# A change to a kernel

A Trainium2 kernel in raw Bass. Each change is traced through the code before it is run; then its result is given, and at the end why.

## The inputs

From the reference program:

~~~python
kernel_name = 'mk_perceiver_d1_seqx_r4_85c551'
~~~

The reference program's inputs, by name, type and shape:

~~~text
x: float32 [64, 32, 256]
ctx_1024: float32 [64, 257, 256]
L0_xattn_Wq: float32 [256, 256]
L0_xattn_bq: float32 [256]
L0_xattn_Wk: float32 [256, 256]
L0_xattn_bk: float32 [256]
L0_xattn_Wv: float32 [256, 256]
L0_xattn_bv: float32 [256]
L0_attn_Wq: float32 [256, 256]
L0_attn_bq: float32 [256]
L0_attn_Wk: float32 [256, 256]
L0_attn_bk: float32 [256]
L0_attn_Wv: float32 [256, 256]
L0_attn_bv: float32 [256]
L0_attn_Wo: float32 [256, 256]
L0_attn_bo: float32 [256]
L0_ffn_gate_W: float32 [256, 8]
L0_ffn_W1: float32 [8, 256, 512]
L0_ffn_b1: float32 [8, 512]
L0_ffn_W2: float32 [8, 512, 256]
L0_ffn_b2: float32 [8, 256]
~~~

## The kernel

This version passes the check below. Parts that the changes do not touch are left out, as marked.

~~~python
from contextlib import ExitStack
import numpy as np
import concourse.bass as bass
from concourse import mybir
ALU = mybir.AluOpType
ACT = mybir.ActivationFunctionType
AX = mybir.AxisListType
F32 = mybir.dt.float32
BF16 = mybir.dt.bfloat16
I32 = mybir.dt.int32
U32 = mybir.dt.uint32
P = 128
B, T, D = 64, 32, 256
S = 257
H, DH = 16, 16
E, HID = 8, 512
N = B * T
GB = P // T
G = N // P
DC = D // P
SK = (S - 1) // P
HC = P // DH
HQ = P // T
TOP = 2
TILES = (N * TOP - E) // P + E
LOOK = 8
# ... lines 27 to 32 stand in the diff
LN_EPS = 1e-5
MASKED = -1e30
C_IDENT = 0
# ... lines 36 to 41 left out
C_TOKEN = C_FIRST + E
C_TILE = C_TOKEN + TOP * 2
C_FULL = C_TILE + TABLE
C_EARLIER = C_FULL + N // P
C_UP_TO = C_EARLIER + P
C_END = C_UP_TO + E * E
# ... lines 48 to 68 left out
    slots = np.zeros((SLOTS, 3), np.int32)
# ... lines 70 to 72 left out
class Group:
    def __init__(self, i, c):
        self.i, self.c, self.p = i, c, c % 2
    def count(self, before=0):
        return self.i * 2 + (self.c + 1 - before)
    def visits(self):
        return self.i + (self.c // 2 + 1)
    def index(self):
        return self.i * 2 + self.c
class Tile:
    def __init__(self, i, c):
        self.i, self.c, self.pair, self.ring, self.slot = i, c, c % 2, c % RING, c % LOOK
    def index(self):
        return self.i * LOOK + self.c
    def count(self, before=0):
        return self.i * LOOK + (self.c + 1 - before)
# ... lines 89 to 92 left out
    def pair_visits(self, before=0):
        return self.i * (LOOK // 2) + (self.c // 2 + 1 - before)
    def ahead(self, n):
# ... lines 96 to 104 stand in the diff
            step(t, *(t.ahead(k) for k in (1, 2, RING)))
    for n in range(whole * LOOK, TILES):
        t = Tile(n // LOOK, n % LOOK)
        step(t, *(t.ahead(k) if n + k < TILES else None for k in (1, 2, RING)))
def wait(engine, semaphore, value):
    if not (isinstance(value, int) and value <= 0):
        engine.wait_ge(semaphore, value)
def pipeline(engine, slot):
    def groups(i, u, known):
        return [Group(i, u - lag) if not known or 0 <= 2 * i + u - lag < G else None for lag in (0, 1, 2, 3, -1)]
    for t in range(4):
        slot(*groups(t // 2, t % 2, True))
# ... lines 117 to 128 stand in the diff
        engine.sem_inc(passed, 1)
def perceiver_layer(nc, x, ctx, consts, slots_init, xWq, xbq, xWk, xbk, xWvT, xbv, WqT, bq, WkT, bk, WvT, bv, WoT, bo,
# ... lines 131 to 133 left out
    with ExitStack() as stack:
        slots = nc.dram_tensor("slots", (SLOTS, 3), I32, kind="Internal").ap()
        choice_rows = nc.dram_tensor("choice_rows", (TOP * N + SLOTS, D), F32, kind="Internal").ap()
        normed_rows = nc.dram_tensor("normed_rows", (N + P, D), F32, kind="Internal").ap()
        def sb(name, shape, dt=F32):
            return stack.enter_context(nc.sbuf_tensor(name, shape, dt))
        def ps(name, shape=(P, 512), dt=F32):
            return stack.enter_context(nc.psum_tensor(name, list(shape), dt))
        def sem(name):
            return stack.enter_context(nc.semaphore(name))
        cst = sb("cst", [P, C_END])
        ident = cst[:, C_IDENT:C_IDENT + P]
# ... lines 146 to 167 left out
        ctx_in = sb("ctx_in", [P, 2, GB, SK, D])
# ... lines 169 to 194 left out
        k_heads = sb("k_heads", [P, DC, GB, HC * T])
# ... lines 196 to 214 left out
        top_gates = sb("top_gates", [P, 8])
        top_experts = sb("top_experts", [P, 8], U32)
        top_expert = sb("top_expert", [P, TOP])
        top_sum = sb("top_sum", [P, 2])
        chosen = sb("chosen", [P, TOP, E])
        routed = sb("routed", [P, E], BF16)
        routed_before = sb("routed_before", [P, 2, E], BF16)
        earlier = sb("earlier", [P, P], BF16)
        ones = sb("ones", [P, P], BF16)
# ... lines 224 to 238 stand in the diff
        tile_row = sb("tile_row", [1, 2, TABLE])
        table = sb("table", [1, 2, TABLE], I32)
# ... lines 241 to 247 stand in the diff
        widths = (RING * D, 2 * D, 2 * D, 2 * HID, 2 * HID)
        xg, xgT, exp_out, hid, hid_relu = (reused[:, sum(widths[:n]):sum(widths[:n + 1])] for n in range(len(widths)))
        xg = xg.rearrange("p (t d) -> p t d", t=RING)
        xgT = xgT.rearrange("p (t c n) -> p t c n", t=2, c=DC)
        exp_out = exp_out.rearrange("p (t d) -> p t d", t=2)
        hid = hid.rearrange("p (t c n) -> p t c n", t=2, c=HID // P)
        hid_relu = hid_relu.rearrange("p (t c n) -> p t c n", t=2, c=HID // P)
        exp_scaled = sb("exp_scaled", [P, 2, D])
        choices = w1[:].rearrange("p e c n -> p (e c n)").rearrange("p (k g d) -> p k g d", k=TOP, g=G)
        turn = [ps("turn0"), ps("turn1")]
        xa = [ps("xa0"), ps("xa1")]
# ... lines 259 to 264 stand in the diff
        out_stored = sem("out_stored")
        ones_set, power_set, fused, fused_copied, fused_bias, bias_copied = (
            sem(n) for n in ("ones_set", "power_set", "fused", "fused_copied", "fused_bias", "bias_copied"))
        names = ("stats1 mv1 eps1 rstd1 xn1 xn1T_ps xn1T_ready x_bv_ready qbk0 qbk_ready qkT_ps qkT_ready "
# ... lines 269 to 272 left out
                 "att_scale_ready attT_ps attT_ready y_ps y_ready yT_ps yT_ready o_ps x2_ready "
                 "stats3 mv3 eps3 rstd3 xn3_ready x3_ready "
# ... lines 275 to 281 stand in the diff
            sem(n) for n in ("slots_empty", "spare_set", "spare_stored", "gate_in", "w1_in", "w2_in", "exp_b_in", "tri_ready"))
        scattered = sem("scattered")
        ids_loaded = [sem(f"ids_loaded{n}") for n in range(LOOK)]
        gathered = [sem(f"gathered{n}") for n in range(RING)]
        scattered_out = [sem("scattered_out0"), sem("scattered_out1")]
        choice_loaded = [sem(f"choice_loaded{n}") for n in range(COMBINE)]
        dve_passed, pool_passed, pe_passed = sem("dve_passed"), sem("pool_passed"), sem("pe_passed")
        s = {n: sem(n) for n in names.split()}
# ... lines 290 to 292 left out
        def load_choice(engine, k, q):
            rows = choice_rows[k * N + q * GC * P:k * N + (q + 1) * GC * P]
            engine.dma_start(choices[:, k, q * GC:(q + 1) * GC], rows.rearrange("(g p) d -> p g d", p=P)).then_inc(choice_loaded[q], 16)
        @block.sync
        def _(sp):
# ... lines 298 to 336 left out
            def load_expert(a):
                src, w, weights_in = (W1, w1, w1_in) if a.p == 0 else (W2, w2, w2_in)
                e = bass.ds(a.i + a.c // 2, 1)
                sp.dma_start(w[:, e].rearrange("p e c n -> p (e c) n"), src[e].rearrange("e (c p) n -> p (e c) n", p=P)).then_inc(weights_in, 16)
                if a.p == 1:
                    sp.dma_start(b2_rows[:, e].rearrange("p e n -> p (e n)"), b2[e].broadcast_to([P, D])).then_inc(exp_b_in, 16)
            def slot(a, b, d, c, f):
                run((store, d))
                if a is not None and not (isinstance(a.i, int) and a.index() + 2 >= G):
# ... lines 346 to 361 stand in the diff
                    sp.wait_ge(scattered_out[t.pair], t.pair_visits() * 16)
                    load_ids(t.ahead(LOOK), first_slot(t.ahead(LOOK)))
            for n in range(TILES, TABLE):
                sp.wait_ge(ids_loaded[n % LOOK], 16 * (TABLE // LOOK))
            for n in (TILES - 2, TILES - 1):
                sp.wait_ge(scattered_out[n % 2], Tile(0, n).pair_visits() * 16)
# ... lines 368 to 375 left out
        def _(pool):
# ... lines 377 to 384 left out
            def rstd_of(g, n):
                pool.wait_ge(s[f"mv{n}"], g.count())
                nc.gpsimd.tensor_tensor(var_eps[:, n - 1], mean_var[:, n - 1, 1:2], eps[:], ALU.add).then_inc(s[f"eps{n}"], 1)
                pool.wait_ge(s[f"eps{n}"], g.count())
                nc.gpsimd.tensor_tensor(rstd[:, n - 1], var_eps[:, n - 1], power[:], ALU.pow).then_inc(s[f"rstd{n}"], 1)
# ... lines 390 to 408 left out
            def residual3(d):
                pool.wait_ge(s["xn3_ready"], d.count())
                nc.gpsimd.tensor_tensor(x3[:, bass.ds(d.index(), 1)], x2[:, d.p].unsqueeze(1), xn3[:, d.p].unsqueeze(1), ALU.add).then_inc(s["x3_ready"], 1)
            def scatter(c):
                if isinstance(c.i, int) and c.index() == 0:
                    pool.wait_ge(slots_empty, 16)
                pool.wait_ge(s["row_ready"], c.count())
# ... lines 416 to 445 stand in the diff
            act.wait_ge(fused, 1)
            nc.scalar.activation(wqk[:], xa[0][:].rearrange("p (c d) -> p c d", c=DC), ACT.Copy, scale=SCALE).then_inc(fused_copied, 1)
            def copy_out(dst, bank, cols, ready, done, g):
                act.wait_ge(s[ready], g.count())
                nc.scalar.copy(dst, bank[:, 0:cols]).then_inc(s[done], 1)
# ... lines 451 to 511 left out
            def slot(a, b, d, c, f):
                run((norm1T, a), (norm3T, c), (self_weightsT, d), (queries, a), (norm2T, b), (gates_exp, c), (self_yT, d),
                    (cross_exp, a), (values, b), (cross_probsT, a), (key_heads, b), (lambda g: turned(g, 0), f),
# ... lines 515 to 523 stand in the diff
            def current_w1(t):
                e = act.value_load(table[0:1, 0, bass.ds(t.index(), 1)], min_val=0, max_val=E - 1)
                wait(act, s["hid_ps"], t.count(2))
# ... lines 527 to 539 stand in the diff
            for q in range(COMBINE):
                load_choice(act, 1, q)
        @block.vector
        def _(dve):
# ... lines 544 to 548 left out
            def mean_of(g, n):
                wait_apart(dve, s[f"stats{n}"], g.count(), dve_passed)
                nc.vector.bn_aggr(mean_var[:, n - 1], stats[:, n - 1]).then_inc(s[f"mv{n}"], 1)
# ... lines 552 to 596 left out
            def weights_sum(c):
# ... lines 598 to 600 left out
                nc.vector.reciprocal(top_sum[:, 1:2], top_sum[:, 0:1]).then_inc(s["top_recip"], 1)
            def chosen_rows(c):
                dve.wait_ge(s["top_expert_ready"], c.count())
                for k in range(TOP):
                    nc.vector.tensor_scalar(chosen[:, k], cst[:, C_EXPERT:C_EXPERT + E], top_expert[:, k:k + 1], None,
                                            ALU.is_equal).then_inc(s["chosen_ready"], 1)
            def routed_rows(c):
# ... lines 608 to 623 stand in the diff
                for k in range(TOP):
                    nc.vector.tensor_tensor_reduce(out=own_place[:, k], in0=chosen[:, k], in1=places[:], scale=1.0, scalar=0.0,
# ... lines 626 to 632 stand in the diff
                    dve.wait_ge(sw_in, 16 * 8)
                dve.wait_ge(s["qk_ps"], b.count())
                rotated(b, sa[0], D, 1, kT, "kT_ready")
                rotated(b, sa[0], 0, 0, qT, "qT_ready")
            def key_heads(b):
# ... lines 638 to 651 left out
            def value_heads(b, n):
                dve.wait_ge(s["vrep_ps"], b.count(1) * 2 + (n + 1))
                nc.vector.tensor_tensor(
                    v_heads[:, 2 * n:2 * n + 2, :, :, 0:DH].rearrange("p b c h w -> p (b c) h w"),
                    sa[1][:].rearrange("p (c h w) -> p c h w", h=HQ, w=DH),
                    vhead_mask.unsqueeze(1).unsqueeze(3).broadcast_to([P, 2 * H // HQ, HQ, DH]), ALU.mult).then_inc(s["v_heads_ready"], 1)
# ... lines 658 to 705 left out
            def slot(a, b, d, c, f):
                run((logits_rows, c), (self_sums, d), (self_scaled, d), (logits_largest, c), (gate_sum_of, c), (gates_of, c),
                    (largest_gates, c), (cross_largest, a), (norm1, f), (cross_bias, a), (largest_experts, c), (weights_sum, c),
                    (chosen_rows, c), (keys_queries, b), (self_end, d), (key_heads, b), (lambda g: value_heads(g, 0), b),
                    (norm3, d), (cross_sum, a), (cross_mix, a), (lambda g: mean_of(g, 1), f), (lambda g: mean_of(g, 3), d),
                    (self_masked, b), (routed_rows, c), (self_largest, b), (lambda g: value_heads(g, 1), b), (slot_rows, c),
# ... lines 712 to 747 stand in the diff
                e = expert_of(t)
                dve.wait_ge(s["hid_ps"], t.count())
                nc.vector.tensor_tensor(hid[:, t.pair].unsqueeze(1), xa[t.pair][:].rearrange("p (e c n) -> p e c n", e=1, c=HID // P),
                                        b1_cols[:, bass.ds(e, 1)].unsqueeze(3).broadcast_to([P, 1, HID // P, P]), ALU.add).then_inc(s["hid_biased"], 1)
# ... lines 752 to 764 stand in the diff
                part = slice(q * GC, (q + 1) * GC)
                dve.wait_ge(choice_loaded[q], 16 * TOP)
                nc.vector.tensor_tensor(choices[:, 0, part], choices[:, 0, part], choices[:, 1, part], ALU.add).then_inc(s["first_added"], 1)
                dve.wait_ge(s["first_added"], q + 1)
                nc.vector.tensor_tensor(x3[:, part], x3[:, part], choices[:, 0, part], ALU.add).then_inc(s["combined"], 1)
        @block.tensor
        def _(pe):
            mm = nc.tensor.matmul
            def transposes(bank, src, n=DC):
                for c in range(n):
                    last = nc.tensor.transpose(bank[:, c * P:(c + 1) * P], src[:, c * P:(c + 1) * P], ident)
                return last
# ... lines 777 to 841 left out
            def logits_rows(c):
# ... lines 843 to 846 left out
                for k in range(DC):
                    last = mm(gp[0:E, 2 * P:3 * P], gate_w[:, k], xn3T[:, k], start=(k == 0), stop=(k == DC - 1))
                last.then_inc(s["logitsT_ps"], 1)
            def logits(c):
                wait_apart(pe, s["logitsT_ready"], c.count(), pe_passed)
                nc.tensor.transpose(gp[:, 3 * P:3 * P + E], logitsT[:], ident[0:E, 0:E]).then_inc(s["logits_ps"], 1)
            def ranks(c):
                wait(pe, s["routed_sum"], c.count(1))
# ... lines 855 to 861 stand in the diff
                for k in range(DC):
                    for j in range(GB):
                        last = mm(xa[0][T * j:T * j + T, 0:S], qkT[:, k, T * j:T * j + T], ctxT[:, a.p, j, k],
                                  start=(k == 0), stop=(k == DC - 1), tile_position=(0, T * j))
                last.then_inc(s["scores"], 1)
            def cross_probsT(a):
# ... lines 868 to 886 left out
            def spread_values(b, n):
                if n == 0:
                    pe.wait_ge(s["vT_ready"], b.count())
                else:
                    pe.wait_ge(s["v_heads_ready"], b.count(1) * 2 + 1)
                for j in range(2):
                    for k in range(DC):
                        last = nc.tensor.transpose(sa[1][:, j * D + k * P:j * D + (k + 1) * P],
                                                   vT[:, k, 2 * n + j].rearrange("p r t -> p (r t)"), ident)
                last.then_inc(s["vrep_ps"], 1)
# ... lines 897 to 922 left out
            def self_out(d):
                pe.wait_ge(s["yT_ready"], d.count())
                for k in range(DC):
                    last = mm(sa[2][:, 0:D], yT[:, k], w_o[:, k], start=(k == 0), stop=(k == DC - 1))
                last.then_inc(s["o_ps"], 1)
            def slot(a, b, d, c, f):
                run((norm1T, a), (norm3T, c), (self_weightsT, d), (queries, a), (logits_rows, c), (self_mix, d), (norm2T, b),
                    (logits, c), (cross_scores, a), (self_yT, d), (projections, b), (self_out, d), (cross_probsT, a),
                    (lambda g: turn_context(g, 0), f), (lambda g: spread_values(g, 0), b), (cross_mix, a), (self_scores, b),
# ... lines 932 to 956 stand in the diff
                if after is not None:
                    turn_rows(after)
# ... lines 959 to 969 stand in the diff
           L0_ffn_gate_W, L0_ffn_W1, L0_ffn_b1, L0_ffn_W2, L0_ffn_b2):
    from concourse import bacc
# ... lines 972 to 991 left out
~~~

## The check

Each version is built for the chip and then run in the instruction-level simulator with its race detector on. The run must end, and the outputs must be finite and agree with the reference within bounds. A version can fail by a data race, a semaphore race, a deadlock, NaN or inf, wrong values, a read of memory that it has not written, or a refusal by the build. The simulator fills memory that was never written with NaN and refuses most reads of bytes that still belong to an earlier tile. The race detector takes semaphore waits and drains, with what follows from them, as order. Queue order serves between TensorE's matmuls and transposes, except in the row-tile case below; on another engine it does not order a compute instruction's write after an earlier compute instruction's read, whatever the distance. It also counts as data races, when nothing orders them, two engines on one PSUM bank and 32-partition quadrant, reads included; two matmuls from different row tiles of one tiling mode into one bank and quadrant; and two Pool instructions in which different Q7 cores both read or both write the same 16 partitions, the cores being counted from each operand's start partition. A wait on an engine's compute instruction covers its earlier compute instructions. Most reads of SBUF or PSUM bytes last written under another tensor's name are refused, padding included.

## Change 1, to the kernel above

~~~diff
--- before.py
+++ after.py
@@ -27,6 +27,9 @@
 RING = 4
 TABLE = -(-TILES // LOOK) * LOOK
 SLOTS = E * N + TABLE * P
+EARLY = LOOK
+EARLY_GROUPS = 12
+LATE = TABLE - EARLY
 COMBINE = 8
 GC = G // COMBINE
 ROPE_BASE = 10000.0
@@ -96,9 +99,6 @@
         return Tile(self.i, self.c + n)
 def tiles(engine, step):
     whole = (TILES - RING) // LOOK
-    for c in range(LOOK):
-        t = Tile(0, c)
-        step(t, *(t.ahead(k) for k in (1, 2, RING)))
     with engine.Fori(1, whole) as i:
         for c in range(LOOK):
             t = Tile(i, c)
@@ -117,12 +117,15 @@
     with engine.Fori(2, G // 2 - 1) as i:
         for u in range(2):
             slot(*groups(i, u, False))
-    for t in range(G - 2, G + 3):
-        slot(*groups(t // 2, t % 2, True))
+    slot(*groups((G - 2) // 2, (G - 2) % 2, True))
+def group(n):
+    return Group(n // 2, n % 2)
+def early(n):
+    return Tile(0, n)
 def run(*steps):
-    for step, group in steps:
-        if group is not None:
-            step(group)
+    for step, which in steps:
+        if which is not None:
+            step(which)
 def wait_apart(engine, semaphore, value, passed):
     wait(engine, semaphore, value)
     if not isinstance(value, int):
@@ -224,15 +227,18 @@
         places = sb("places", [P, E])
         own_place = sb("own_place", [P, TOP, E])
         place = sb("place", [P, TOP])
-        place_slot = sb("place_slot", [P, TOP], I32)
+        place_slot = sb("place_slot", [P, 2, TOP], I32)
         token = sb("token", [P, TOP, 2])
-        slot_row = sb("slot_row", [P, TOP, 3], I32)
+        slot_row = sb("slot_row", [P, 2, TOP, 3], I32)
         counts = sb("counts", [1, E])
         started = sb("started", [1, E, N // P])
         tile_count = sb("tile_count", [1, E])
         up_to = sb("up_to", [1, E, E])
         tile_end = sb("tile_end", [1, E])
         row_skip = sb("row_skip", [1, E])
+        early_count = sb("early_count", [1, E])
+        early_gain = sb("early_gain", [1, E])
+        tile_start = sb("tile_start", [1, LATE])
         passed = sb("passed", [1, TABLE, E])
         passed_rows = sb("passed_rows", [1, TABLE, E])
         tile_expert = sb("tile_expert", [1, 2, TABLE])
@@ -241,7 +247,7 @@
         w1 = sb("w1", [P, E, DC, HID])
         w2 = sb("w2", [P, E, HID // P, D])
         b1_cols = sb("b1_cols", [P, E, HID // P])
-        w1_now = k_heads[:].rearrange("p c b k -> p (c b k)").rearrange("p (t c n) -> p t c n", t=2, c=DC)
+        w1_now = ctx_in[:, 0].rearrange("p b s d -> p (b s d)").rearrange("p (t c n) -> p t c n", t=2, c=DC)
         b2_rows = sb("b2_rows", [P, E, D])
         ids = sb("ids", [P, LOOK, 3], I32)
         reused = ctxT[:].rearrange("p g b c s -> p (g b c s)")
@@ -259,6 +265,10 @@
         sa = [ps("sa0"), ps("sa1"), ps("sa2")]
         gp = ps("gp")
         exp_bank = [sa[2], gp]
+        def turn_bank(t):
+            return turn[0] if isinstance(t.i, int) and t.index() < EARLY else turn[t.pair]
+        def down_bank(t):
+            return turn[1] if isinstance(t.i, int) and t.index() < EARLY else exp_bank[t.pair]
         consts_in, xw_in, xb_in, sw_in, rows_in = (sem(n) for n in ("consts_in", "xw_in", "xb_in", "sw_in", "rows_in"))
         x_loaded = [sem("x_loaded0"), sem("x_loaded1")]
         ctx_loaded = [sem("ctx_loaded0"), sem("ctx_loaded1")]
@@ -275,7 +285,7 @@
                  "xn3T_ps xn3T_ready logitsT_ps logitsT_ready logits_ps logit_bias_ready gate_exp_ready "
                  "gate_recip gates_ready top_gates_ready top_index top_expert_ready chosen_ready routed_ready "
                  "routed_sum rank_ps places_ready place_ready place_slot_ready top_sum_ready top_recip row_ready token_ready "
-                 "counts_ps table_step table_ready "
+                 "table_step table_ready "
                  "xgT_ps xgT_ready w1_ready hid_ps hid_biased hid_ready exp_ps exp_out_ready exp_scaled_ready first_added combined")
         rows_stored = [sem("rows_stored0"), sem("rows_stored1")]
         slots_empty, spare_set, spare_stored, gate_in, w1_in, w2_in, exp_b_in, tri_ready = (
@@ -346,16 +356,18 @@
                     load(Group(a.i, a.c + 2))
                 run((load_expert, a))
             pipeline(sp, slot)
-            sp.wait_ge(s["table_ready"], 1)
             def first_slot(t):
                 return sp.value_load(table[0:1, 1, bass.ds(t.index(), 1)], min_val=0, max_val=SLOTS - P)
             def load_ids(t, first):
                 sp.dma_start(ids[:, t.slot], slots[bass.ds(first, P)]).then_inc(ids_loaded[t.slot], 16)
-            first = first_slot(Tile(0, 0))
+            run((store, group(13)), (load_expert, group(15)))
+            sp.wait_ge(s["table_ready"], 1)
+            sp.wait_ge(scattered, 16 * TOP * EARLY_GROUPS)
+            for n in range(EARLY):
+                load_ids(early(n), first_slot(early(n)))
+            run((store, group(14)), (store, group(15)))
+            sp.wait_ge(s["table_ready"], 2)
             sp.wait_ge(scattered, 16 * TOP * G)
-            load_ids(Tile(0, 0), first)
-            for n in range(1, LOOK):
-                load_ids(Tile(0, n), first_slot(Tile(0, n)))
             with sp.Fori(0, (TABLE - LOOK) // LOOK) as i:
                 for c in range(LOOK):
                     t = Tile(i, c)
@@ -416,30 +428,47 @@
                 wait_apart(pool, s["place_slot_ready"], c.count(), pool_passed)
                 for k in range(TOP):
                     nc.gpsimd.indirect_dma_start(
-                        out=slots, out_offset=bass.IndirectOffsetOnAxis(ap=place_slot[:, k:k + 1], axis=0),
-                        in_=slot_row[:, k], in_offset=None).then_inc(scattered, 16)
+                        out=slots, out_offset=bass.IndirectOffsetOnAxis(ap=place_slot[:, c.p, k:k + 1], axis=0),
+                        in_=slot_row[:, c.p, k], in_offset=None).then_inc(scattered, 16)
             def slot(a, b, d, c, f):
                 run((key_heads, b), (lambda g: rstd_of(g, 1), f), (lambda g: rstd_of(g, 3), d), (less_largest, b), (residual3, d),
                     (residual1, f), (lambda g: rstd_of(g, 2), a), (residual2, a), (scatter, c))
             pipeline(pool, slot)
-            for sm in rows_stored:
-                pool.wait_ge(sm, 16 * (G // 2))
-            pool.wait_ge(spare_stored, 16)
             def gather(t):
                 wait_apart(pool, ids_loaded[t.slot], t.slot_visits() * 16, pool_passed)
                 nc.gpsimd.indirect_dma_start(
                     out=xg[:, t.ring], out_offset=None, in_=normed_rows,
                     in_offset=bass.IndirectOffsetOnAxis(ap=ids[:, t.slot, 0:1], axis=0)).then_inc(gathered[t.ring], 16)
-            for n in range(RING):
-                gather(Tile(0, n))
-            def step(t, following, after, ahead):
-                if ahead is not None:
-                    pool.wait_ge(s["xgT_ps"], t.count())
-                    gather(ahead)
+            def gather_after(t):
+                pool.wait_ge(s["xgT_ps"], t.count())
+                gather(t.ahead(RING))
+            def scatter_out(t):
                 wait_apart(pool, s["exp_scaled_ready"], t.count(), pool_passed)
                 nc.gpsimd.indirect_dma_start(
                     out=choice_rows, out_offset=bass.IndirectOffsetOnAxis(ap=ids[:, t.slot, 2:3], axis=0),
                     in_=exp_scaled[:, t.pair], in_offset=None).then_inc(scattered_out[t.pair], 16)
+            run((key_heads, group(14)), (lambda g: rstd_of(g, 3), group(13)), (less_largest, group(14)), (residual3, group(13)))
+            for sm in rows_stored:
+                pool.wait_ge(sm, 16 * (EARLY_GROUPS // 2))
+            pool.wait_ge(spare_stored, 16)
+            pool.wait_ge(s["scores"], G - 1)
+            for n in range(RING):
+                gather(early(n))
+            run((lambda g: rstd_of(g, 2), group(15)), (residual2, group(15)), (scatter, group(12)))
+            run((key_heads, group(15)), (lambda g: rstd_of(g, 3), group(14)), (less_largest, group(15)), (residual3, group(14)),
+                (gather_after, early(0)), (scatter, group(13)), (scatter_out, early(0)), (gather_after, early(1)))
+            run((lambda g: rstd_of(g, 3), group(15)), (residual3, group(15)), (scatter_out, early(1)), (gather_after, early(2)),
+                (scatter, group(14)))
+            run((scatter_out, early(2)), (gather_after, early(3)), (scatter, group(15)), (scatter_out, early(3)),
+                (scatter_out, early(4)), (scatter_out, early(5)))
+            for sm in rows_stored:
+                pool.wait_ge(sm, 16 * (G // 2))
+            run((gather_after, early(4)), (gather_after, early(5)), (scatter_out, early(6)), (gather_after, early(6)),
+                (scatter_out, early(7)), (gather_after, early(7)))
+            def step(t, following, after, ahead):
+                if ahead is not None:
+                    gather_after(t)
+                scatter_out(t)
             tiles(pool, step)
         @block.scalar
         def _(act):
@@ -515,9 +544,11 @@
                     (lambda g: turned(g, 1), f), (cross_mixT, a), (lambda g: turned(g, 2), f), (lambda g: turned(g, 3), f),
                     (self_exp, b), (turned_last, f))
             pipeline(act, slot)
-            def step(t, following, after, ahead):
+            def relu(t):
                 act.wait_ge(s["hid_biased"], t.count())
                 nc.scalar.activation(hid_relu[:, t.pair], hid[:, t.pair], ACT.Relu).then_inc(s["hid_ready"], 1)
+            def step(t, following, after, ahead):
+                relu(t)
                 if after is not None:
                     current_w1(after)
                     expert_xT(after)
@@ -527,13 +558,23 @@
                 nc.scalar.copy(w1_now[:, t.pair].unsqueeze(1), w1[:, bass.ds(e, 1)]).then_inc(s["w1_ready"], 1)
             def expert_xT(t):
                 act.wait_ge(s["xgT_ps"], t.count())
-                nc.scalar.copy(xgT[:, t.pair], turn[t.pair][:, 0:D].rearrange("p (c t) -> p c t", c=DC)).then_inc(s["xgT_ready"], 1)
+                nc.scalar.copy(xgT[:, t.pair], turn_bank(t)[:, 0:D].rearrange("p (c t) -> p c t", c=DC)).then_inc(s["xgT_ready"], 1)
+            run((norm1T, group(15)), (norm3T, group(12)), (self_weightsT, group(13)), (queries, group(15)), (norm2T, group(14)),
+                (gates_exp, group(12)), (self_yT, group(13)), (cross_exp, group(15)), (values, group(14)), (cross_probsT, group(15)),
+                (key_heads, group(14)), (cross_mixT, group(15)), (self_exp, group(14)))
             act.wait_ge(w1_in, E * 16)
             act.wait_ge(s["table_ready"], 1)
-            current_w1(Tile(0, 0))
-            current_w1(Tile(0, 1))
-            expert_xT(Tile(0, 0))
-            expert_xT(Tile(0, 1))
+            run((current_w1, early(0)), (expert_xT, early(0)), (current_w1, early(1)), (expert_xT, early(1)))
+            run((norm3T, group(13)), (self_weightsT, group(14)), (norm2T, group(15)), (gates_exp, group(13)), (self_yT, group(14)),
+                (relu, early(0)), (values, group(15)), (key_heads, group(15)), (current_w1, early(2)), (expert_xT, early(2)),
+                (self_exp, group(15)), (relu, early(1)), (current_w1, early(3)), (expert_xT, early(3)))
+            run((norm3T, group(14)), (self_weightsT, group(15)), (gates_exp, group(14)), (self_yT, group(15)),
+                (relu, early(2)), (current_w1, early(4)), (expert_xT, early(4)))
+            run((norm3T, group(15)), (relu, early(3)), (current_w1, early(5)), (gates_exp, group(15)), (expert_xT, early(5)),
+                (relu, early(4)), (current_w1, early(6)), (expert_xT, early(6)), (relu, early(5)), (current_w1, early(7)),
+                (expert_xT, early(7)), (relu, early(6)))
+            act.wait_ge(s["table_ready"], 2)
+            run((current_w1, early(8)), (relu, early(7)), (expert_xT, early(8)), (current_w1, early(9)), (expert_xT, early(9)))
             tiles(act, step)
             for n in (TILES - 2, TILES - 1):
                 act.wait_ge(scattered_out[n % 2], Tile(0, n).pair_visits() * 16)
@@ -608,16 +649,20 @@
                 dve.wait_ge(s["chosen_ready"], c.count() * TOP)
                 nc.vector.tensor_tensor(routed[:], chosen[:, 0], chosen[:, 1], ALU.add).then_inc(s["routed_ready"], 1)
             def slot_rows(c):
-                wait(dve, scattered, c.count(1) * (16 * TOP))
+                wait(dve, scattered, c.count(2) * (16 * TOP))
                 dve.wait_ge(s["top_recip"], c.count())
-                nc.vector.tensor_scalar(slot_row[:, :, 1].bitcast(F32), top_gates[:, 0:TOP], top_sum[:, 1:2], None, ALU.mult)
-                nc.vector.tensor_copy(slot_row[:, :, 0:3:2], token[:]).then_inc(s["row_ready"], 1)
+                nc.vector.tensor_scalar(slot_row[:, c.p, :, 1].bitcast(F32), top_gates[:, 0:TOP], top_sum[:, 1:2], None, ALU.mult)
+                nc.vector.tensor_copy(slot_row[:, c.p, :, 0:3:2], token[:]).then_inc(s["row_ready"], 1)
                 dve.wait_ge(s["routed_ready"], c.count())
                 nc.vector.tensor_tensor(routed_before[:, 1 - c.p], routed_before[:, c.p], routed[:], ALU.add).then_inc(s["routed_sum"], 1)
                 dve.wait_ge(s["row_ready"], c.count())
                 nc.vector.tensor_scalar(token[:], token[:], float(P), None, ALU.add).then_inc(s["token_ready"], 1)
             def gate_places(c):
                 dve.wait_ge(s["rank_ps"], c.count())
+                if isinstance(c.i, int) and c.index() == EARLY_GROUPS - 1:
+                    nc.vector.tensor_scalar(counts[:], gp[0:1, 3 * P + 2 * E:3 * P + 3 * E], 1.0 - P, None, ALU.add).then_inc(s["table_step"], 1)
+                if isinstance(c.i, int) and c.index() == G - 1:
+                    nc.vector.tensor_copy(counts[:], gp[0:1, 3 * P + 2 * E:3 * P + 3 * E]).then_inc(s["table_step"], 1)
                 nc.vector.tensor_tensor(places[:], gp[:, 3 * P + E:3 * P + 2 * E], cst[:, C_FIRST:C_FIRST + E], ALU.add).then_inc(s["places_ready"], 1)
             def own_places(c):
                 dve.wait_ge(s["places_ready"], c.count())
@@ -626,7 +671,7 @@
                                                    op0=ALU.mult, op1=ALU.add, accum_out=place[:, k:k + 1]).then_inc(s["place_ready"], 1)
             def own_slots(c):
                 dve.wait_ge(s["place_ready"], c.count() * TOP)
-                nc.vector.tensor_copy(place_slot[:], place[:]).then_inc(s["place_slot_ready"], 1)
+                nc.vector.tensor_copy(place_slot[:, c.p], place[:]).then_inc(s["place_slot_ready"], 1)
             nc.vector.tensor_copy(token[:], cst[:, C_TOKEN:C_TOKEN + TOP * 2].rearrange("p (k c) -> p k c", k=TOP)).then_inc(s["token_ready"], 1)
             def keys_queries(b):
                 if isinstance(b.i, int) and b.index() == 0:
@@ -712,36 +757,54 @@
                     (gate_places, c), (normed3, d), (normed1, f), (cross_end, a), (norm2, a), (bias_score, f), (bias_score_end, f),
                     (lambda g: mean_of(g, 2), a), (own_places, c), (own_slots, c), (normed2, a))
             pipeline(dve, slot)
-            dve.wait_ge(s["counts_ps"], 1)
-            nc.vector.tensor_copy(counts[:], sa[0][0:1, 0:E]).then_inc(s["table_step"], 1)
-            dve.wait_ge(s["table_step"], 1)
-            nc.vector.tensor_tensor(started[:], counts[:].unsqueeze(2).broadcast_to([1, E, N // P]),
-                                    cst[0:1, C_FULL:C_FULL + N // P].unsqueeze(1).broadcast_to([1, E, N // P]),
-                                    ALU.is_gt).then_inc(s["table_step"], 1)
-            dve.wait_ge(s["table_step"], 2)
-            nc.vector.tensor_reduce(tile_count[:], started[:], AX.X, ALU.add).then_inc(s["table_step"], 1)
-            dve.wait_ge(s["table_step"], 3)
-            nc.vector.tensor_tensor(up_to[:], tile_count[:].unsqueeze(1).broadcast_to([1, E, E]),
-                                    cst[0:1, C_UP_TO:C_UP_TO + E * E].rearrange("p (a b) -> p a b", a=E), ALU.mult).then_inc(s["table_step"], 1)
-            dve.wait_ge(s["table_step"], 4)
-            nc.vector.tensor_reduce(tile_end[:], up_to[:], AX.X, ALU.add).then_inc(s["table_step"], 1)
-            nc.vector.tensor_scalar(row_skip[:], tile_count[:], -float(P), float(N), ALU.mult, ALU.add).then_inc(s["table_step"], 1)
-            dve.wait_ge(s["table_step"], 5)
-            tile_number = cst[0:1, C_TILE:C_TILE + TABLE]
-            nc.vector.tensor_tensor(passed[:], tile_number.unsqueeze(2).broadcast_to([1, TABLE, E]),
-                                    tile_end[:].unsqueeze(1).broadcast_to([1, TABLE, E]), ALU.is_ge).then_inc(s["table_step"], 1)
-            dve.wait_ge(s["table_step"], 7)
-            nc.vector.tensor_tensor(passed_rows[:], passed[:], row_skip[:].unsqueeze(1).broadcast_to([1, TABLE, E]),
-                                    ALU.mult).then_inc(s["table_step"], 1)
-            nc.vector.tensor_reduce(tile_expert[:, 0], passed[:], AX.X, ALU.add).then_inc(s["table_step"], 1)
-            dve.wait_ge(s["table_step"], 8)
-            nc.vector.tensor_reduce(tile_row[:, 0], passed_rows[:], AX.X, ALU.add).then_inc(s["table_step"], 1)
-            dve.wait_ge(s["table_step"], 10)
-            nc.vector.tensor_scalar(table[:, 0], tile_expert[:, 0], float(E - 1), None, ALU.min)
-            nc.vector.scalar_tensor_tensor(out=table[:, 1], in0=tile_number, scalar=float(P), in1=tile_row[:, 0],
-                                           op0=ALU.mult, op1=ALU.add).then_inc(s["table_ready"], 1)
-            dve.wait_ge(s["table_ready"], 1)
-            dve.wait_ge(exp_b_in, (E + HID // P) * 16)
+            tile_number = cst[0:1, C_TILE:C_TILE + LATE]
+            def tiles_of_experts(done):
+                dve.wait_ge(s["table_step"], done + 1)
+                nc.vector.tensor_tensor(started[:], counts[:].unsqueeze(2).broadcast_to([1, E, N // P]),
+                                        cst[0:1, C_FULL:C_FULL + N // P].unsqueeze(1).broadcast_to([1, E, N // P]),
+                                        ALU.is_gt).then_inc(s["table_step"], 1)
+                dve.wait_ge(s["table_step"], done + 2)
+                nc.vector.tensor_reduce(tile_count[:], started[:], AX.X, ALU.add).then_inc(s["table_step"], 1)
+                dve.wait_ge(s["table_step"], done + 3)
+                nc.vector.tensor_tensor(up_to[:], tile_count[:].unsqueeze(1).broadcast_to([1, E, E]),
+                                        cst[0:1, C_UP_TO:C_UP_TO + E * E].rearrange("p (a b) -> p a b", a=E), ALU.mult).then_inc(s["table_step"], 1)
+                nc.vector.tensor_scalar(row_skip[:], tile_count[:], -float(P), float(N), ALU.mult, ALU.add).then_inc(s["table_step"], 1)
+                dve.wait_ge(s["table_step"], done + 4)
+                nc.vector.tensor_reduce(tile_end[:], up_to[:], AX.X, ALU.add).then_inc(s["table_step"], 1)
+                dve.wait_ge(s["table_step"], done + 6)
+                return done + 6
+            def tiles_passed(done, n):
+                nc.vector.tensor_tensor(passed[:, 0:n], tile_number[:, 0:n].unsqueeze(2).broadcast_to([1, n, E]),
+                                        tile_end[:].unsqueeze(1).broadcast_to([1, n, E]), ALU.is_ge).then_inc(s["table_step"], 1)
+                dve.wait_ge(s["table_step"], done + 1)
+                nc.vector.tensor_tensor(passed_rows[:, 0:n], passed[:, 0:n], row_skip[:].unsqueeze(1).broadcast_to([1, n, E]),
+                                        ALU.mult).then_inc(s["table_step"], 1)
+                nc.vector.tensor_reduce(tile_expert[:, 0, 0:n], passed[:, 0:n], AX.X, ALU.add).then_inc(s["table_step"], 1)
+                dve.wait_ge(s["table_step"], done + 2)
+                nc.vector.tensor_reduce(tile_row[:, 0, 0:n], passed_rows[:, 0:n], AX.X, ALU.add).then_inc(s["table_step"], 1)
+                dve.wait_ge(s["table_step"], done + 4)
+                return done + 4
+            def early_table():
+                done = tiles_passed(tiles_of_experts(0), EARLY)
+                nc.vector.tensor_scalar(table[:, 0, 0:EARLY], tile_expert[:, 0, 0:EARLY], float(E - 1), None, ALU.min)
+                nc.vector.scalar_tensor_tensor(out=table[:, 1, 0:EARLY], in0=tile_number[:, 0:EARLY], scalar=float(P), in1=tile_row[:, 0, 0:EARLY],
+                                               op0=ALU.mult, op1=ALU.add).then_inc(s["table_ready"], 1)
+                nc.vector.tensor_scalar(early_count[:], tile_end[:], float(EARLY), None, ALU.min).then_inc(s["table_step"], 1)
+                dve.wait_ge(s["table_step"], done + 1)
+                nc.vector.tensor_scalar(early_gain[:], early_count[:], -1.0, early_count[:, E - 1:E], ALU.mult, ALU.add).then_inc(s["table_step"], 1)
+                nc.vector.tensor_scalar(tile_start[:], tile_number, early_count[:, 0:1], float(P), ALU.add, ALU.mult).then_inc(s["table_step"], 1)
+                dve.wait_ge(s["table_step"], done + 2)
+                nc.vector.tensor_tensor(early_gain[:, 0:E - 1], early_count[:, 1:E], early_count[:, 0:E - 1], ALU.subtract).then_inc(s["table_step"], 1)
+            EARLY_STEPS = 14
+            def late_table():
+                done = tiles_of_experts(EARLY_STEPS)
+                nc.vector.tensor_tensor(tile_end[:], tile_end[:], early_count[:], ALU.subtract).then_inc(s["table_step"], 1)
+                nc.vector.scalar_tensor_tensor(out=row_skip[:], in0=early_gain[:], scalar=float(P), in1=row_skip[:],
+                                               op0=ALU.mult, op1=ALU.add).then_inc(s["table_step"], 1)
+                dve.wait_ge(s["table_step"], done + 2)
+                tiles_passed(done + 2, LATE)
+                nc.vector.tensor_scalar(table[:, 0, EARLY:TABLE], tile_expert[:, 0, 0:LATE], float(E - 1), None, ALU.min)
+                nc.vector.tensor_tensor(table[:, 1, EARLY:TABLE], tile_start[:], tile_row[:, 0, 0:LATE], ALU.add).then_inc(s["table_ready"], 1)
             def expert_of(t):
                 return dve.value_load(table[0:1, 0, bass.ds(t.index(), 1)], min_val=0, max_val=E - 1)
             def hidden(t):
@@ -752,13 +815,49 @@
             def step(t, following, after, ahead):
                 if following is not None:
                     hidden(following)
+                expert_out(t)
+            def expert_out(t):
                 e = expert_of(t)
                 dve.wait_ge(s["exp_ps"], t.count())
-                nc.vector.tensor_tensor(exp_out[:, t.pair].unsqueeze(1), exp_bank[t.pair][:, 0:D].unsqueeze(1), b2_rows[:, bass.ds(e, 1)], ALU.add).then_inc(s["exp_out_ready"], 1)
+                nc.vector.tensor_tensor(exp_out[:, t.pair].unsqueeze(1), down_bank(t)[:, 0:D].unsqueeze(1), b2_rows[:, bass.ds(e, 1)], ALU.add).then_inc(s["exp_out_ready"], 1)
                 dve.wait_ge(s["exp_out_ready"], t.count())
                 wait(dve, scattered_out[t.pair], t.pair_visits(1) * 16)
                 nc.vector.tensor_scalar(exp_scaled[:, t.pair], exp_out[:, t.pair], ids[:, t.slot, 1:2].bitcast(F32), None, ALU.mult).then_inc(s["exp_scaled_ready"], 1)
-            hidden(Tile(0, 0))
+            def first_table(g):
+                early_table()
+                dve.wait_ge(s["table_ready"], 1)
+            def last_table(g):
+                late_table()
+                dve.wait_ge(s["table_ready"], 2)
+            run((logits_rows, group(12)), (self_sums, group(13)), (self_scaled, group(13)), (logits_largest, group(12)),
+                (gate_sum_of, group(12)), (gates_of, group(12)), (largest_gates, group(12)), (cross_largest, group(15)),
+                (cross_bias, group(15)), (largest_experts, group(12)), (weights_sum, group(12)), (chosen_rows, group(12)),
+                (first_table, group(15)), (keys_queries, group(14)), (self_end, group(13)), (key_heads, group(14)),
+                (lambda g: value_heads(g, 0), group(14)), (norm3, group(13)), (cross_sum, group(15)), (cross_mix, group(15)),
+                (lambda g: mean_of(g, 3), group(13)), (self_masked, group(14)), (routed_rows, group(12)), (self_largest, group(14)),
+                (lambda g: value_heads(g, 1), group(14)), (slot_rows, group(12)), (gate_places, group(12)), (normed3, group(13)),
+                (cross_end, group(15)), (norm2, group(15)), (lambda g: mean_of(g, 2), group(15)), (own_places, group(12)),
+                (own_slots, group(12)), (normed2, group(15)))
+            dve.wait_ge(exp_b_in, (E + HID // P) * 16)
+            run((logits_rows, group(13)), (self_sums, group(14)), (self_scaled, group(14)), (logits_largest, group(13)),
+                (gate_sum_of, group(13)), (gates_of, group(13)), (largest_gates, group(13)), (largest_experts, group(13)),
+                (weights_sum, group(13)), (chosen_rows, group(13)), (hidden, early(0)), (keys_queries, group(15)),
+                (self_end, group(14)), (key_heads, group(15)), (lambda g: value_heads(g, 0), group(15)), (norm3, group(14)),
+                (lambda g: mean_of(g, 3), group(14)), (self_masked, group(15)), (routed_rows, group(13)), (self_largest, group(15)),
+                (lambda g: value_heads(g, 1), group(15)), (hidden, early(1)), (slot_rows, group(13)), (gate_places, group(13)),
+                (normed3, group(14)), (expert_out, early(0)), (own_places, group(13)), (own_slots, group(13)))
+            run((logits_rows, group(14)), (self_sums, group(15)), (self_scaled, group(15)), (logits_largest, group(14)),
+                (gate_sum_of, group(14)), (gates_of, group(14)), (largest_gates, group(14)), (hidden, early(2)),
+                (largest_experts, group(14)), (weights_sum, group(14)), (chosen_rows, group(14)), (expert_out, early(1)),
+                (self_end, group(15)), (norm3, group(15)), (lambda g: mean_of(g, 3), group(15)), (routed_rows, group(14)),
+                (slot_rows, group(14)), (normed3, group(15)), (gate_places, group(14)), (own_places, group(14)),
+                (own_slots, group(14)), (hidden, early(3)))
+            run((expert_out, early(2)), (logits_rows, group(15)), (logits_largest, group(15)), (gate_sum_of, group(15)),
+                (gates_of, group(15)), (largest_gates, group(15)), (largest_experts, group(15)), (weights_sum, group(15)),
+                (chosen_rows, group(15)), (routed_rows, group(15)), (hidden, early(4)), (slot_rows, group(15)),
+                (gate_places, group(15)), (own_places, group(15)), (own_slots, group(15)), (expert_out, early(3)),
+                (hidden, early(5)), (last_table, group(15)), (expert_out, early(4)), (hidden, early(6)), (expert_out, early(5)),
+                (hidden, early(7)), (expert_out, early(6)), (expert_out, early(7)), (hidden, early(8)))
             tiles(dve, step)
             dve.wait_ge(s["x3_ready"], G)
             for q in range(COMBINE):
@@ -855,7 +954,12 @@
                 pe.wait_ge(s["routed_ready"], c.count())
                 rank = gp[:, 3 * P + E:3 * P + 2 * E]
                 mm(rank, earlier[:], routed[:], start=True, stop=False)
-                mm(rank, ones[:], routed_before[:, c.p], start=False, stop=True).then_inc(s["rank_ps"], 1)
+                last = mm(rank, ones[:], routed_before[:, c.p], start=False, stop=True)
+                if isinstance(c.i, int) and c.index() in (EARLY_GROUPS - 1, G - 1):
+                    so_far = gp[0:1, 3 * P + 2 * E:3 * P + 3 * E]
+                    mm(so_far, ones[:, 0:1], routed[:], start=True, stop=False)
+                    last = mm(so_far, ones[:, 0:1], routed_before[:, c.p], start=False, stop=True)
+                last.then_inc(s["rank_ps"], 1)
             def cross_scores(a):
                 pe.wait_ge(s["qkT_ready"], a.count())
                 pe.wait_ge(s["ctxT_ready"], a.count() * 5)
@@ -932,25 +1036,38 @@
                     (lambda g: turn_context(g, 1), f), (cross_mixT, a), (lambda g: spread_values(g, 1), b),
                     (lambda g: turn_context(g, 2), f), (lambda g: turn_context(g, 3), f), (ranks, c), (cross_out, a), (turn_last, f))
             pipeline(pe, slot)
-            pe.wait_ge(s["routed_sum"], G)
-            mm(sa[0][0:1, 0:E], ones[:, 0:1], routed_before[:, G % 2], start=True, stop=True).then_inc(s["counts_ps"], 1)
-            pe.wait_ge(w2_in, E * 16)
-            pe.wait_ge(s["table_ready"], 1)
             def expert_of(t):
                 return pe.value_load(table[0:1, 0, bass.ds(t.index(), 1)], min_val=0, max_val=E - 1)
-            for _ in range(25):
-                nc.tensor.transpose(turn[1][:, 0:P], ident, ident)
             def turn_rows(t):
                 pe.wait_ge(gathered[t.ring], t.ring_visits() * 16)
-                transposes(turn[t.pair], xg[:, t.ring]).then_inc(s["xgT_ps"], 1)
-            def up(t):
-                pe.wait_ge(s["w1_ready"], t.count())
-                pe.wait_ge(s["xgT_ready"], t.count())
-                for m in range(HID // P):
+                transposes(turn_bank(t), xg[:, t.ring]).then_inc(s["xgT_ps"], 1)
+            def up_half(t, half):
+                for m in range(half * 2, half * 2 + 2):
                     for k in range(DC):
                         last = mm(xa[t.pair][:, m * P:(m + 1) * P], w1_now[:, t.pair, k, m * P:(m + 1) * P], xgT[:, t.pair, k],
                                   start=(k == 0), stop=(k == DC - 1))
-                last.then_inc(s["hid_ps"], 1)
+                return last
+            def up_first(t):
+                pe.wait_ge(s["w1_ready"], t.count())
+                pe.wait_ge(s["xgT_ready"], t.count())
+                up_half(t, 0)
+            def up_rest(t):
+                up_half(t, 1).then_inc(s["hid_ps"], 1)
+            def up(t):
+                up_first(t)
+                up_rest(t)
+            def down_half(t, half):
+                e = expert_of(t)
+                for k in range(half * 2, half * 2 + 2):
+                    last = mm(down_bank(t)[:, 0:D].unsqueeze(1), hid_relu[:, t.pair, k], w2[:, bass.ds(e, 1), k], start=(k == 0), stop=(k == HID // P - 1))
+                return last
+            def down_first(t):
+                if t.index() > 0:
+                    pe.wait_ge(s["exp_out_ready"], t.count(1))
+                pe.wait_ge(s["hid_ready"], t.count())
+                down_half(t, 0)
+            def down_rest(t):
+                down_half(t, 1).then_inc(s["exp_ps"], 1)
             def step(t, following, after, ahead):
                 if following is not None:
                     up(following)
@@ -959,11 +1076,36 @@
                 e = expert_of(t)
                 pe.wait_ge(s["hid_ready"], t.count())
                 for k in range(HID // P):
-                    last = mm(exp_bank[t.pair][:, 0:D].unsqueeze(1), hid_relu[:, t.pair, k], w2[:, bass.ds(e, 1), k], start=(k == 0), stop=(k == HID // P - 1))
+                    last = mm(down_bank(t)[:, 0:D].unsqueeze(1), hid_relu[:, t.pair, k], w2[:, bass.ds(e, 1), k], start=(k == 0), stop=(k == HID // P - 1))
                 last.then_inc(s["exp_ps"], 1)
-            turn_rows(Tile(0, 0))
-            up(Tile(0, 0))
-            turn_rows(Tile(0, 1))
+            run((norm1T, group(15)), (norm3T, group(12)), (self_weightsT, group(13)), (queries, group(15)), (logits_rows, group(12)),
+                (self_mix, group(13)), (norm2T, group(14)), (logits, group(12)), (cross_scores, group(15)), (self_yT, group(13)),
+                (projections, group(14)), (self_out, group(13)), (cross_probsT, group(15)),
+                (lambda g: spread_values(g, 0), group(14)), (cross_mix, group(15)), (self_scores, group(14)),
+                (cross_mixT, group(15)), (lambda g: spread_values(g, 1), group(14)), (ranks, group(12)), (cross_out, group(15)),
+                (turn_rows, early(0)))
+            pe.wait_ge(s["xgT_ready"], 1)
+            run((turn_rows, early(1)),)
+            run((norm3T, group(13)), (self_weightsT, group(14)), (logits_rows, group(13)), (self_mix, group(14)), (up, early(0)),
+                (norm2T, group(15)), (logits, group(13)), (self_yT, group(14)), (projections, group(15)), (self_out, group(14)),
+                (up, early(1)), (turn_rows, early(2)), (lambda g: spread_values(g, 0), group(15)), (self_scores, group(15)),
+                (lambda g: spread_values(g, 1), group(15)), (ranks, group(13)))
+            pe.wait_ge(w2_in, E * 16)
+            pe.wait_ge(s["table_ready"], 1)
+            run((down_first, early(0)), (down_rest, early(0)), (up, early(2)), (turn_rows, early(3)))
+            run((norm3T, group(14)), (self_weightsT, group(15)), (logits_rows, group(14)), (self_mix, group(15)), (logits, group(14)),
+                (down_first, early(1)), (self_yT, group(15)), (down_rest, early(1)), (self_out, group(15)), (up, early(3)),
+                (ranks, group(14)), (turn_rows, early(4)), (down_first, early(2)))
+            run((norm3T, group(15)), (down_rest, early(2)), (logits_rows, group(15)), (up_first, early(4)), (logits, group(15)),
+                (up_rest, early(4)), (turn_rows, early(5)), (down_first, early(3)), (down_rest, early(3)), (ranks, group(15)),
+                (up, early(5)), (turn_rows, early(6)), (down_first, early(4)), (down_rest, early(4)),
+                (up, early(6)), (turn_rows, early(7)), (down_first, early(5)), (down_rest, early(5)),
+                (up, early(7)), (down_first, early(6)), (down_rest, early(6)), (down_first, early(7)), (down_rest, early(7)))
+            pe.wait_ge(s["table_ready"], 2)
+            turn_rows(early(8))
+            up(early(8))
+            pe.wait_ge(s["exp_out_ready"], EARLY)
+            turn_rows(early(9))
             tiles(pe, step)
 def kernel(x, ctx_1024, L0_xattn_Wq, L0_xattn_bq, L0_xattn_Wk, L0_xattn_bk, L0_xattn_Wv, L0_xattn_bv,
            L0_attn_Wq, L0_attn_bq, L0_attn_Wk, L0_attn_bk, L0_attn_Wv, L0_attn_bv, L0_attn_Wo, L0_attn_bo,
~~~

### Trace

1. Hunks in order.
   - Constants: EARLY=8, EARLY_GROUPS=12, LATE=32. With N=2048 and G=16, TILES=39 and TABLE=40.
   - `tiles` loses its trip for tiles 0..7, and `pipeline` stops at t=14.
   - `place_slot` and `slot_row` gain a parity dimension. `early_count`, `early_gain` and `tile_start` are new.
   - `w1_now` moves from `k_heads` to `ctx_in[:, 0]`.
   - Tiles 0..7 turn rows in `turn[0]` and go down in `turn[1]`. `counts_ps` goes away.
   - SP loads 8 ids after `scattered` 384 and the rest after 512.
   - Pool, ACT, DVE and PE get hand-interleaved tails.
   - `slot_rows` waits `c.count(2)` instead of `c.count(1)`.
   - `ranks` writes totals into `gp`, and the table is built in two parts.

2. Does the early table hold only full tiles? At group 11, `counts` = total-127, and `is_gt` against multiples of 128 gives floor(total/128). 3072 routed rows over 8 experts give at least (3072-8*127)/128, so 17 tiles or more. Eight full tiles always exist.

3. `table_step` by hand.
   - Early: `counts` 1, `started` 2, `tile_count` 3, `up_to` 4, `row_skip` 5, `tile_end` 6. Then `passed` 7, `passed_rows` 8, `tile_expert` 9, `tile_row` 10, `early_count` 11, `early_gain` 12, `tile_start` 13, second `early_gain` 14.
   - `EARLY_STEPS = 14` agrees, and the second `counts` makes 15, as `done + 1` asks.
   - Late row of expert e: 128(n'+ec[0]) + sum(N-128tc+128gain) = eN+128(n'-end[e-1]+ec[e]). That is the wanted row after ec[e]-ec[e-1] early tiles. `early_gain[7]` = -8+8 = 0. The values are right.

4. Reused bytes.
   - `xg`, `xgT` and `exp_out` fill columns 0..2047 of `ctxT`; one parity is 4*2*257 = 2056. Group 14 (parity 0) is finished by `pool.wait_ge(s["scores"], G - 1)`.
   - `hid` at 2048..3071 enters parity 1. It is written after `hid_ps`, which follows `cross_scores(15)` on PE.
   - `w1_now` needs 2*2*512 = 2048 columns, and `ctx_in[:, 0]` has 4*2*256 = 2048. ACT writes it after `cross_mixT(15)`, which follows PE's mix of group 14. This holds on the printed order; the bodies are left out.

5. Banks of the early tiles.
   - `turn_rows(1)` follows `pe.wait_ge(s["xgT_ready"], 1)`. Rows 2..8 each follow an `up` that waited on the preceding `xgT_ready`.
   - `turn[1]` is guarded by `exp_out_ready, t.count(1)`, and tile 9's rows by `exp_out_ready` 8.
   - `xa[0]` at `up(2)` follows `down_first(0)`, which waited `hid_ready` 1; the same holds for 3 to 9.
   - `so_far` sits at columns 400..407 of `gp`. Its `start` clears quadrant 0's bits only after `rank` has finished.

6. Could the tails deadlock?
   - DVE `expert_out(2)` needs `scatter_out(0)`, which on Pool follows `scatter(13)`, ready from DVE's second run.
   - `expert_out(3)` needs `scatter_out(1)`, behind `residual3(15)`, ready from the third run.
   - `expert_out(5)` needs `scatter_out(3)`, behind `scatter(15)`, whose `own_slots(15)` comes earlier on DVE.
   - Tile 8's ids need `table_ready` 2 and `scattered` 512, both without tile 8. No cycle shows in the printed lines.

7. SP's `sp.wait_ge(scattered, 16 * TOP * EARLY_GROUPS)` is 384. Can group 12's scatter add to it? On Pool `(scatter, group(12))` follows `gather(early(n))` for n=0..3. Each waits on `ids_loaded`, which SP loads only after the 384. So exactly groups 0..11 can meet it. `rows_stored` at 96 takes groups 0..11 by parity. Store 12 is issued in the pipeline, and what orders it after store 10 is in left-out lines.

8. `slot_rows`: `wait(dve, scattered, c.count(2) * (16 * TOP))`. Run it in the loop for c=6: 5*32 = 160, meant as groups 0..4 complete. What may be issued by then?
   - `scatter(5)` waits only on `row_ready` 6 and `place_slot_ready` 6. DVE gave both in the preceding slot, after its own wait of 4*32 = 128 (groups 0..3).
   - So groups 4 and 5 can both be in flight: four DMAs, 64 increments, on the single semaphore `scattered`.
   - The count may reach 160 from 128 by both DMAs of group 4, or by one of group 4 and one of group 5, or by partial increments of each.
   - With the old `count(1)`, all that was issued equalled the threshold, so only one set of increments could meet it.

9. Does anything order group 4's completion before group 5's issue? Pool's `scatter` holds no wait on `scattered`, and DVE has only the 128. Queue order is no substitute. The Trainium skill's DMA page says two DMAs through one engine are not ordered in completion. It also warns that with two DMAs in flight on one semaphore, the later one's early engine increments can fill the count, and asks for one semaphore per in-flight slot. `scattered_out`, `gathered` and `ids_loaded` are split that way; `scattered` is not.

10. Consequence: DVE then overwrites `slot_row[:, c.p]`, and in `own_slots` `place_slot[:, c.p]`, possibly while group 4's scatter still reads them. The first trips are clean: c=0 gives -32 and c=1 gives 0, both skipped. c=2 wants 32 with groups 0 and 1 possibly in flight, so the fault begins there. For c=13's own wait the order of step 7 closes it, but that is far later.

11. Weighing: the table arithmetic, banks, reused buffers and engine order close as far as printed. The wait in `slot_rows` from c=2 on can be met by different increments of the one `scattered` semaphore. This is met in the early trips, before any tail code, and the race over `slot_row` follows from it. The forecast is a semaphore race. What remains open is whether the detector takes scatters of one Pool queue as completing in order, in which case the version would pass.

Verdict before the run: it fails with a semaphore race (chance of passing: 38 in 100).

### Result

The version failed with a semaphore race.

~~~text
SemaphoreRace: DVE (I-2489) waits for semaphore $126 scattered >= 32, which can be met by Pool (I-647) (incremented it to 16), Pool (I-650) (incremented it to 32) and also by Pool (I-703) (incremented it to 48), Pool (I-706) (incremented it to 64): on hardware the wait may pass after either.
~~~

## Trying a fix

Steps 8 and 9 found this: DVE's wait for `scattered >= 32` is group 2's, I-647 and I-650 are likely group 0's scatters, I-703 and I-706 group 1's. A semaphore per parity of `c.p` makes every wait need all its issued increments, keeping two groups in flight.

~~~diff
--- before.py
+++ after.py
@@ -291,5 +291,5 @@
         slots_empty, spare_set, spare_stored, gate_in, w1_in, w2_in, exp_b_in, tri_ready = (
             sem(n) for n in ("slots_empty", "spare_set", "spare_stored", "gate_in", "w1_in", "w2_in", "exp_b_in", "tri_ready"))
-        scattered = sem("scattered")
+        scattered = [sem("scattered0"), sem("scattered1")]
         ids_loaded = [sem(f"ids_loaded{n}") for n in range(LOOK)]
         gathered = [sem(f"gathered{n}") for n in range(RING)]
@@ -363,10 +363,12 @@
             run((store, group(13)), (load_expert, group(15)))
             sp.wait_ge(s["table_ready"], 1)
-            sp.wait_ge(scattered, 16 * TOP * EARLY_GROUPS)
+            for sm in scattered:
+                sp.wait_ge(sm, 16 * TOP * (EARLY_GROUPS // 2))
             for n in range(EARLY):
                 load_ids(early(n), first_slot(early(n)))
             run((store, group(14)), (store, group(15)))
             sp.wait_ge(s["table_ready"], 2)
-            sp.wait_ge(scattered, 16 * TOP * G)
+            for sm in scattered:
+                sp.wait_ge(sm, 16 * TOP * (G // 2))
             with sp.Fori(0, (TABLE - LOOK) // LOOK) as i:
                 for c in range(LOOK):
@@ -430,5 +432,5 @@
                     nc.gpsimd.indirect_dma_start(
                         out=slots, out_offset=bass.IndirectOffsetOnAxis(ap=place_slot[:, c.p, k:k + 1], axis=0),
-                        in_=slot_row[:, c.p, k], in_offset=None).then_inc(scattered, 16)
+                        in_=slot_row[:, c.p, k], in_offset=None).then_inc(scattered[c.p], 16)
             def slot(a, b, d, c, f):
                 run((key_heads, b), (lambda g: rstd_of(g, 1), f), (lambda g: rstd_of(g, 3), d), (less_largest, b), (residual3, d),
@@ -650,5 +652,5 @@
                 nc.vector.tensor_tensor(routed[:], chosen[:, 0], chosen[:, 1], ALU.add).then_inc(s["routed_ready"], 1)
             def slot_rows(c):
-                wait(dve, scattered, c.count(2) * (16 * TOP))
+                wait(dve, scattered[c.p], (c.i + c.c // 2) * (16 * TOP))
                 dve.wait_ge(s["top_recip"], c.count())
                 nc.vector.tensor_scalar(slot_row[:, c.p, :, 1].bitcast(F32), top_gates[:, 0:TOP], top_sum[:, 1:2], None, ALU.mult)
~~~

For group c the wait now counts c//2 earlier groups of its parity, and group c's own scatter follows through `row_ready`. SP's waits become 192 and 256 on each semaphore; groups 12 and 13 still follow the early gathers. With `counts_ps` dropped, the extra semaphore only brings their number back to what it was before change 1. The first fault stopped the run early, so a race in the hand-written tails or in an order set by left-out lines may still show. A pass is somewhat more likely than not. Chance of passing: 66 in 100.

The patched version passed the check.

The run confirms that two parity semaphores clear the reported race and that no later one shows under the detector; the patched version was not run on a chip. The patch cures the fault and adds no order beyond need: DVE still lets one earlier group's scatters stay in flight. It gives up no overlap, only one more semaphore. "likely group 0's" and "likely group 1's" rest on the counts, since the message names no group.

## Why change 1 failed

The Trainium skill's DMA page decides it: with two DMAs in flight on one semaphore, the later one's engine completions can fill the earlier one's count. Before the change, `c.count(1)` waited for everything issued: at c=1, 32 with only group 0 out.

A chip would be exposed too: DVE could rewrite `slot_row[:, c.p]` while group 0's scatter still reads it, sending wrong rows to `slots` (likely, not run).

The trace in hindsight. The forecast was right; steps 8 to 10 decided it. Recounted: 5*32 = 160 at c=6, 64 increments from four scatters, 384 and 512 on SP, 14 early table steps, 2056 and 2048 columns, `gp` columns 400 to 407. One detail of step 10 is false: c=1 falls inside the `Fori` of `pipeline`, where the value is not an int, so its wait is issued and met at 0 rather than skipped; the fault still begins at c=2. The result settles the closing doubt: the detector does not take scatters on one Pool queue as completing in order. Steps 4 and 7 rested in part on left-out lines. The first result said nothing about the tails; the patched version passed with them unchanged. The question of step 7, what orders store 12 after store 10, cannot be read from the printed lines; the check reported no race there.

To carry over. When a buffer is doubled and its reuse wait relaxed by one group, check whether two groups' DMAs can now be in flight on the one semaphore waited on; if so, the threshold no longer names which of them finished.
